# A change to a kernel

A Trainium2 kernel in raw Bass. Each change is traced through the code before it is run; then its result is given, and at the end why.

## The inputs

From the reference program:

~~~python
kernel_name = 'mk_flamingo_gated_d4_seqx_r8_bd17b5'
~~~

The reference program's inputs, by name, type and shape:

~~~text
x: float32 [32, 128, 128]
ctx_1024: float32 [32, 77, 128]
mask_BxSxS2_if1: int32 [32, 128, 77]
g_xattn: float32 [4]
g_ffn: float32 [4]
L0_xattn_W: float32 [128, 256]
L0_xattn_b: float32 [128]
L0_ffn_w_gate: float32 [384, 128]
L0_ffn_w_up: float32 [384, 128]
L0_ffn_w_down: float32 [128, 384]
L1_xattn_in_proj_weight: float32 [384, 128]
L1_xattn_in_proj_bias: float32 [384]
L1_xattn_out_w: float32 [128, 128]
L1_xattn_out_b: float32 [128]
L1_ffn_Wp: float32 [128, 128]
L1_ffn_sim_matrix: float32 [8, 128]
L1_ffn_temperature: float32 []
L1_ffn_W1: float32 [8, 128, 512]
L1_ffn_b1: float32 [8, 512]
L1_ffn_W2: float32 [8, 512, 128]
L1_ffn_b2: float32 [8, 128]
L2_xattn_Wq: float32 [128, 128]
L2_xattn_Wkv: float32 [128, 256]
L2_xattn_Wproj: float32 [128, 128]
L2_xattn_q_gamma: float32 [8]
L2_xattn_k_gamma: float32 [8]
L2_ffn_W1: float32 [128, 512]
L2_ffn_b1: float32 [512]
L2_ffn_quantum_phases: float32 [512]
L2_ffn_quantum_weights_real: float32 [512]
L2_ffn_quantum_weights_imag: float32 [512]
L2_ffn_W2: float32 [512, 128]
L2_ffn_b2: float32 [128]
L3_xattn_Wq: float32 [128, 128]
L3_xattn_Wk: float32 [128, 128]
L3_xattn_Wv: float32 [128, 128]
L3_xattn_Wo: float32 [128, 128]
L3_xattn_bo: float32 [128]
L3_ffn_gate_w: float32 [16, 128]
L3_ffn_Wg: float32 [16, 512, 128]
L3_ffn_Wu: float32 [16, 512, 128]
L3_ffn_Wd: float32 [16, 128, 512]
L3_ffn_Sg: float32 [256, 128]
L3_ffn_Su: float32 [256, 128]
L3_ffn_Sd: float32 [128, 256]
~~~

## The kernel

This version passes the check below. Parts that the changes do not touch are left out, as marked.

~~~python
from contextlib import ExitStack
import concourse.bass as bass
from concourse import mybir
F32 = mybir.dt.float32
BF16 = mybir.dt.bfloat16
I32 = mybir.dt.int32
I16 = mybir.dt.int16
ALU = mybir.AluOpType
ACT = mybir.ActivationFunctionType
X = mybir.AxisListType.X
RMAX = bass.bass_isa.ReduceOp.max
P = 128
D = 128
NT = 32
# ... lines 15 to 34 left out
    def one(self, name):
        self.made.append(self.nc.alloc_semaphore(f"{self.stage}_{name}"))
        return self.made[-1]
# ... lines 38 to 380 left out
def attention(nc, t, d, layer, gate_at, bias_v=False, bias_out=False, masked=False):
    AHEAD = 4
# ... lines 383 to 624 left out
def quantised_ffn(nc, t, d, gate_at, later):
# ... lines 626 to 628 left out
    W = C * BLK
# ... lines 630 to 641 left out
        after = Norm(nc, ctx, t, "l0f_after", Sems(nc, ctx, "l0f_after"), two_blocks(t["stage"]), ("pool", "pool", "pool", "act"), bank=4, chunks=(TB,) * NBLK, like=norm)
# ... lines 643 to 1093 left out
        one, two = t["hots"]
# ... lines 1095 to 1126 left out
def token_layer(nc, u, d, E, K, gate_at, out):
    STEPS, HIGH = 15, 8
    C = 2
    G = TB
# ... lines 1131 to 1136 left out
    W, R, AHEAD = 3, 4, 4
# ... lines 1138 to 1140 left out
    with ExitStack() as ctx:
# ... lines 1142 to 1154 left out
        row_came = [s.one(f"row_came{p}") for p in range(R)]
# ... lines 1156 to 1182 left out
        xg, xgT, gx = sbs("xg", [P, TB, D + E], R), up_sb, ga
# ... lines 1184 to 1224 left out
        def _(pool):
# ... lines 1226 to 1251 left out
            def spot(g, i):
                return bass.IndirectOffsetOnAxis(ap=u["slots"][:, g * TB + i:g * TB + i + 1], axis=0)
            def load_rows(g):
                for i in range(TB):
                    pool.indirect_dma_start(out=xg[g % R][:, i, :], out_offset=None, in_=u["rows"], in_offset=spot(g, i)).then_inc(row_came[g % R], 16)
            def add_rows(g):
                for i in range(TB):
                    pool.indirect_dma_start(out=out_rows, out_offset=spot(g, i), in_=y[g % 2][:, i, :], in_offset=None, compute_op=ALU.add).then_inc(y_added, 16)
# ... lines 1260 to 1262 left out
            for g in range(R):
# ... lines 1264 to 1268 left out
            for g in range(E):
# ... lines 1270 to 1273 left out
                if g + R < E:
                    pool.wait_ge(taken, g + R + 1)
                pause()
                pool.wait_ge(pool_step, R + g + 1)
                add_rows(g)
                if g + R < E:
                    load_rows(g + R)
# ... lines 1281 to 1340 left out
        def _(pe):
# ... lines 1342 to 1403 left out
            def turn_rows(g):
                pe.wait_ge(row_came[g % R], 16 * TB * (g // R + 1))
                if g >= 1:
                    pe.wait_ge(row_kept, g)
                for i in range(TB):
                    ins = pe.transpose(ps[:, 6, i * P:(i + 1) * P], xg[g % R][:, i, 0:D], ident[:])
# ... lines 1410 to 1456 left out
        def _(v):
# ... lines 1458 to 1545 left out
            def weigh(g):
# ... lines 1547 to 1549 left out
                v.scalar_tensor_tensor(y[g % 2], ps[:, 4 + g % 2, :].rearrange("p (i d) -> p i d", d=D), gate,
                                       xg[g % R][:, :, D + g:D + g + 1].broadcast_to([P, TB, D]), ALU.mult, ALU.mult).then_inc(y_ready, 1)
# ... lines 1552 to 1585 left out
def slot_lists(nc, u, stage, E, NG, two_choices):
    G = u["G"]
# ... lines 1588 to 1592 left out
    with ExitStack() as ctx:
# ... lines 1594 to 1621 left out
        W = E * NT
# ... lines 1623 to 1673 left out
        def _(v):
# ... lines 1675 to 1686 left out
            if two_choices:
# ... lines 1688 to 1691 left out
                v.tensor_copy(u["dest"][:], lo[:])
# ... lines 1693 to 1722 left out
def chosen_experts(nc, u, d, stage, E, NG, C):
    G = u["G"]
    GS = G * P
    W = 3
# ... lines 1727 to 1730 left out
    with ExitStack() as ctx:
# ... lines 1732 to 1746 left out
        def _(pool):
            pool.memset(zero[:], 0.0).then_inc(load_step, 1)
            for g in range(NG):
# ... lines 1750 to 1754 left out
                for i in range(G):
                    pool.indirect_dma_start(out=xg[r][:, i, :], out_offset=None, in_=u["rows"],
                                            in_offset=bass.IndirectOffsetOnAxis(ap=u["slots"][:, g * G + i:g * G + i + 1], axis=0)).then_inc(x_came[r], 16)
        @block.sync
        def _(sp):
            def load(g):
                r = g % W
                e = sp.value_load(u["expert_of"][0:1, g:g + 1], min_val=0, max_val=E - 1)
                src = d[f"{stage}_W"][bass.ds(e, 1), :, :].rearrange("e p n -> (e p) n")
# ... lines 1764 to 1795 left out
            def up(g):
                pe.wait_ge(x_kept, g + 1)
                pe.wait_ge(up_came[g % W], 16 * (g // W + 1))
                for c in range(C):
                    if g >= 1:
                        pe.wait_ge(acted, C * (g - 1) + c + 1)
                    pe.matmul(ps[:, c, 0:GS], wu[g % W][:, c * P:(c + 1) * P], xgT[g % 2][:], start=True, stop=True).then_inc(made, 1)
            def down(g):
                pe.wait_ge(acted, C * (g + 1))
                pe.wait_ge(down_came[g % W], 16 * (g // W + 1))
                if g >= 2:
                    pe.wait_ge(y_ready, g - 1)
                for i in range(G):
                    for c in range(C):
                        ins = pe.matmul(ps[:, 4 + g % 2, i * P:(i + 1) * P], h[g % 2][:, c, i * P:(i + 1) * P], wd[g % W][:, c * P:(c + 1) * P],
                                        start=(c == 0), stop=(c == C - 1))
                ins.then_inc(down_made, 1)
            turn(0)
            for g in range(NG):
                up(g)
                if g + 1 < NG:
                    turn(g + 1)
                if g >= 1:
                    down(g - 1)
            down(NG - 1)
        @block.scalar
        def _(sc):
            def keep(g):
                sc.wait_ge(x_turned, g + 1)
                if g >= 2:
                    sc.wait_ge(made, C * (g - 1))
                sc.activation(xgT[g % 2][:], ps[:, 6 + g % 2, 0:GS], ACT.Copy).then_inc(x_kept, 1)
            def gelu(g, c):
                sc.wait_ge(made, C * g + c + 1)
                if c == 0:
                    sc.wait_ge(down_came[g % W], 16 * (g // W + 1))
                    if g >= 2:
                        sc.wait_ge(down_made, g - 1)
                sc.activation(h[g % 2][:, c, :], ps[:, c, 0:GS], ACT.Gelu, bias=wd[g % W][:, C * P + c:C * P + c + 1]).then_inc(acted, 1)
            sc.activation(warm[:], u["eps"][:], ACT.Gelu).then_inc(table_in, 1)
            keep(0)
            for g in range(NG):
                for c in range(C):
                    gelu(g, c)
                if g + 1 < NG:
                    keep(g + 1)
        @block.vector
        def _(v):
            def mask(c):
                p, n = c % 2, c * MT
                v.wait_ge(m_came[p], 16 * (c // 2 + 1))
                if c >= 2:
                    v.wait_ge(m_used[p], 2 * (c // 2))
                v.tensor_scalar(nonzero[p][:], u["maski"][p][:], 0.0, None, ALU.not_equal).then_inc(m_tested[p], 1)
                v.wait_ge(m_tested[p], c // 2 + 1)
                v.tensor_reduce(u["row_any"][:, n:n + MT], nonzero[p][:].rearrange("p (n k) -> p n k", k=KEYS), X, ALU.max).then_inc(m_used[p], 1)
                v.tensor_scalar(u["maskall"][:, n * KEYS:(n + MT) * KEYS], nonzero[p][:], -1.0, -NEG * float(HD) ** 0.5, ALU.add,
                                ALU.mult).then_inc(m_used[p], 1)
            for g in range(NG):
                if g - 1 in MASK_AT:
                    mask(MASK_AT[g - 1])
                v.wait_ge(down_made, g + 1)
                if g >= W:
                    v.wait_ge(y_stored[g % W], 16 * (g // W))
                b2 = wd[g % W][:, C * P + C:C * P + C + D]
                v.tensor_tensor(y[g % W][:], ps[:, 4 + g % 2, 0:GS].rearrange("p (i d) -> p i d", d=D),
                                b2.unsqueeze(1).broadcast_to([P, G, D]), ALU.add).then_inc(y_ready, 1)
def combine_project(nc, t, d, layer, later):
    KB = 352
    NK = NT * KEYS // KB
    R = 8
    with ExitStack() as ctx:
        s = Sems(nc, ctx, layer + "c")
        loads, halved, added, stat, var_ready, rooted, recip, scaled, normed, turned, kept = (
            s.one("loads"), s.one("halved"), s.one("added"), s.one("stat"), s.one("var_ready"), s.one("rooted"), s.one("recip"),
            s.one("scaled"), s.one("normed"), s.one("turned"), s.one("kept"))
        q_made, q_squared, q_summed, q_rooted, q_inverted, q_normed, q_turned, q_kept = (
            s.one("q_made"), s.one("q_squared"), s.one("q_summed"), s.one("q_rooted"), s.one("q_inverted"), s.one("q_normed"),
            s.one("q_turned"), s.one("q_kept"))
        k_made, k_squared, k_kept, k_summed, k_rooted, k_inverted, k_spread, k_normed, v_made, v_kept = (
            s.one("k_made"), s.one("k_squared"), s.one("k_kept"), s.one("k_summed"), s.one("k_rooted"), s.one("k_inverted"),
            s.one("k_spread"), s.one("k_normed"), s.one("v_made"), s.one("v_kept"))
        w_later, kl_made, kl_kept, vl_made, vl_kept = s.one("w_later"), s.one("kl_made"), s.one("kl_kept"), s.one("vl_made"), s.one("vl_kept")
        came = [s.one(f"came{r}") for r in range(R)]
        load_step = s.one("load_step")
        ps, w = t["ps"], t["wstat"]
        def sbs(name, shape, n):
            return [ctx.enter_context(nc.sbuf_tensor(f"{layer}_c_{name}{p}", shape, F32)) for p in range(n)]
        yg, xn, qsq, qn = sbs("yg", [P, 2, D], R), sbs("xn", [P, BLK], 2), sbs("qsq", [P, BLK], 2), sbs("qn", [P, BLK], 2)
        st, mv, rstd, shift = sbs("st", [P, NT, 6], 1)[0], sbs("mv", [P, NT, 2], 1)[0], sbs("rstd", [P, NT], 1)[0], sbs("shift", [P, NT], 1)[0]
        qsum, ksq, kroot = sbs("qsum", [P, NT, HEADS], 1)[0], sbs("ksq", [P, KB], 2), sbs("kroot", [P, KB], 1)[0]
        zero, for_load = (sbs(n, [P, 1], 1)[0] for n in ("zero", "for_load"))
        to_heads, to_features = t["to_heads"], t["to_features"]
        gamma_q, gamma_k = t["cols"][:, 0:1], t["cols"][:, 1:2]
        block = ctx.enter_context(nc.Block())
        tiles = lambda b: range(b * TB, (b + 1) * TB)
        at = lambda b: slice(b * TB, (b + 1) * TB)
        cols = lambda n: slice(n * P, (n + 1) * P)
        @block.sync
        def _(sp):
            sp.dma_start(w[:, 0:512], d[f"{layer}_W"]).then_inc(loads, 16)
            sp.dma_start(t["cols"][:, 0:2], d[f"{layer}_gamma"]).then_inc(loads, 16)
            sp.dma_start(t["w_later"][:], d[f"{later}_W"]).then_inc(w_later, 16)
        @block.gpsimd
        def _(pool):
            pool.memset(zero[:], 0.0).then_inc(load_step, 1)
# ... lines 1902 to 1907 stand in the diff
                    pool.indirect_dma_start(out=yg[n % R][:, c, :], out_offset=None, in_=t["y_rows"],
                                            in_offset=bass.IndirectOffsetOnAxis(ap=t["dest"][:, c * NT + n:c * NT + n + 1], axis=0)).then_inc(came[n % R], 16)
        @block.tensor
        def _(pe):
            pe.wait_ge(loads, 32)
            def key(c):
                if c >= 1:
                    pe.wait_ge(k_kept, c)
                pe.matmul(ps[:, 6, 0:KB], w[:, 128:256], t["ctxT"][:, c * KB:(c + 1) * KB], start=True, stop=True).then_inc(k_made, 1)
            def key_sum(c):
                pe.wait_ge(k_squared, c + 1)
                first = P - HEADS - HEADS * c
                pe.matmul(ps[:, 7, 0:KB], to_heads[:, first:first + P], ksq[c % 2][:], start=(c == 0), stop=(c == NK - 1)).then_inc(k_summed, 1)
            def key_spread(c):
                if c == 0:
                    pe.wait_ge(k_inverted, 1)
                if c >= 2:
                    pe.wait_ge(k_normed, c - 1)
                pe.matmul(ps[:, 6 + c % 2, 0:KB], to_features[:, c, :], kroot[:], start=True, stop=True).then_inc(k_spread, 1)
            def values(b):
                if b >= 1:
                    pe.wait_ge(v_kept, b)
                for i, n in enumerate(tiles(b)):
                    ins = pe.matmul(ps[0:KEYS, 5, i * P:(i + 1) * P], t["ctxT"][:, n * KEYS:(n + 1) * KEYS], w[:, 256:384], start=True, stop=True)
                ins.then_inc(v_made, 1)
            def turn(b):
                pe.wait_ge(normed, b + 1)
                if b >= 2:
                    pe.wait_ge(kept, b - 1)
                for i in range(TB):
                    ins = pe.transpose(ps[:, b % 2, i * P:(i + 1) * P], xn[b % 2][:, i * P:(i + 1) * P], t["ident"][:])
                ins.then_inc(turned, 1)
            def query(b):
                pe.wait_ge(kept, b + 1)
                if b >= 2:
                    pe.wait_ge(q_normed, b - 1)
                for i, n in enumerate(tiles(b)):
                    ins = pe.matmul(ps[:, 2 + b % 2, i * P:(i + 1) * P], t["xnT"][:, cols(n)], w[:, 0:128], start=True, stop=True)
                ins.then_inc(q_made, 1)
            def turn_query(b):
                pe.wait_ge(q_normed, b + 1)
                if b >= 1:
                    pe.wait_ge(q_kept, b)
                for i in range(TB):
                    ins = pe.transpose(ps[:, 4, i * P:(i + 1) * P], qn[b % 2][:, i * P:(i + 1) * P], t["ident"][:])
                ins.then_inc(q_turned, 1)
            def later_key(c):
                if c == 0:
                    pe.wait_ge(w_later, 16)
                    pe.wait_ge(k_normed, NK)
                else:
                    pe.wait_ge(kl_kept, c)
                pe.matmul(ps[:, 6, 0:KB], t["w_later"][:, 128:256], t["ctxT"][:, c * KB:(c + 1) * KB], start=True, stop=True).then_inc(kl_made, 1)
            def later_values(b):
                if b >= 1:
                    pe.wait_ge(vl_kept, b)
                for i, n in enumerate(tiles(b)):
                    ins = pe.matmul(ps[0:KEYS, 7, i * P:(i + 1) * P], t["ctxT"][:, n * KEYS:(n + 1) * KEYS], t["w_later"][:, 256:384], start=True, stop=True)
                ins.then_inc(vl_made, 1)
            for c in range(NK + 1):
                if c < NK:
                    key(c)
                if c >= 1:
                    key_sum(c - 1)
            values(0)
            for c in range(NK):
                key_spread(c)
            for b in range(NBLK):
                turn(b)
                if b >= 1:
                    turn_query(b - 1)
                if b + 1 < NBLK:
                    values(b + 1)
                query(b)
                if b < NK:
                    later_key(b)
                later_values(b)
            turn_query(NBLK - 1)
        @block.scalar
        def _(sc):
            sc.wait_ge(loads, 32)
            def key(c):
                sc.wait_ge(k_made, c + 1)
                if c >= 2:
                    sc.wait_ge(k_summed, c - 1)
                sc.activation(ksq[c % 2][:], ps[:, 6, 0:KB], ACT.Square).then_inc(k_squared, 1)
                sc.activation(t["kT"][:, c * KB:(c + 1) * KB], ps[:, 6, 0:KB], ACT.Copy).then_inc(k_kept, 1)
            def values(b):
                sc.wait_ge(v_made, b + 1)
                sc.activation(t["vall"][:, b * BLK:(b + 1) * BLK], ps[0:KEYS, 5, :], ACT.Copy).then_inc(v_kept, 1)
            def root(b):
                sc.wait_ge(var_ready, TB * (b + 1))
                sc.activation(rstd[:, at(b)], mv[:, at(b), 1], ACT.Sqrt, bias=t["eps_ln"][:]).then_inc(rooted, 1)
            def centre(b):
                sc.wait_ge(scaled, b + 1)
                if b >= 2:
                    sc.wait_ge(turned, b - 1)
                for i, n in enumerate(tiles(b)):
                    ins = sc.activation(xn[b % 2][:, i * P:(i + 1) * P], t["x"][:, cols(n)], ACT.Identity, scale=rstd[:, n:n + 1], bias=shift[:, n:n + 1])
                ins.then_inc(normed, 1)
            def keep(b):
                sc.wait_ge(turned, b + 1)
                sc.activation(t["xnT"][:, b * BLK:(b + 1) * BLK], ps[:, b % 2, :], ACT.Copy).then_inc(kept, 1)
            def square(b):
                sc.wait_ge(q_made, b + 1)
                if b >= 2:
                    sc.wait_ge(q_summed, b - 1)
                sc.activation(qsq[b % 2][:], ps[:, 2 + b % 2, :], ACT.Square).then_inc(q_squared, 1)
            def root_query(b):
                sc.wait_ge(q_summed, b + 1)
                sc.activation(qsum[:, at(b), :], qsum[:, at(b), :], ACT.Sqrt, scale=1.0 / HD, bias=t["eps"][:]).then_inc(q_rooted, 1)
            def keep_query(b):
                sc.wait_ge(q_turned, b + 1)
                sc.activation(t["xnT"][:, b * BLK:(b + 1) * BLK], ps[:, 4, :], ACT.Copy, scale=gamma_q).then_inc(q_kept, 1)
            def later_key(c):
                sc.wait_ge(kl_made, c + 1)
                sc.activation(t["kT_later"][:, c * KB:(c + 1) * KB], ps[:, 6, 0:KB], ACT.Copy).then_inc(kl_kept, 1)
            def later_values(b):
                sc.wait_ge(vl_made, b + 1)
                sc.activation(t["vall_later"][:, b * BLK:(b + 1) * BLK], ps[0:KEYS, 7, :], ACT.Copy).then_inc(vl_kept, 1)
            for c in range(NK):
                key(c)
            sc.wait_ge(k_summed, NK)
            sc.activation(kroot[:], ps[:, 7, 0:KB], ACT.Sqrt, bias=t["eps"][:]).then_inc(k_rooted, 1)
            values(0)
            for b in range(NBLK):
                root(b)
                if b >= 1:
                    root_query(b - 1)
                centre(b)
                keep(b)
                if b + 1 < NBLK:
                    values(b + 1)
                square(b)
                if b >= 1:
                    keep_query(b - 1)
                if b < NK:
                    later_key(b)
                later_values(b)
            root_query(NBLK - 1)
            keep_query(NBLK - 1)
        @block.vector
        def _(v):
            v.wait_ge(loads, 32)
            def add(b):
                for n in tiles(b):
                    v.wait_ge(came[n % R], 32 * (n // R + 1))
                    v.scalar_tensor_tensor(t["x"][:, cols(n)], yg[n % R][:, 0, :], t["share"][:, n:n + 1], t["x"][:, cols(n)],
                                           ALU.mult, ALU.add).then_inc(halved, 1)
                for n in tiles(b):
                    v.wait_ge(halved, n + 1)
                    v.scalar_tensor_tensor(t["x"][:, cols(n)], yg[n % R][:, 1, :], t["share"][:, NT + n:NT + n + 1], t["x"][:, cols(n)],
                                           ALU.mult, ALU.add).then_inc(added, 1)
            def stats(b):
                for n in tiles(b):
                    v.wait_ge(added, n + 1)
                    v.bn_stats(st[:, n, :], t["x"][:, cols(n)]).then_inc(stat, 1)
                for n in tiles(b):
                    v.wait_ge(stat, n + 1)
                    v.bn_aggr(mv[:, n, :], st[:, n, :]).then_inc(var_ready, 1)
            def scales(b):
                v.wait_ge(rooted, b + 1)
                v.reciprocal(rstd[:, at(b)], rstd[:, at(b)]).then_inc(recip, 1)
                v.wait_ge(recip, b + 1)
                v.scalar_tensor_tensor(shift[:, at(b)], mv[:, at(b), 0], -1.0, rstd[:, at(b)], ALU.mult, ALU.mult).then_inc(scaled, 1)
            def sum_query(b):
                v.wait_ge(q_squared, b + 1)
                v.tensor_reduce(qsum[:, at(b), :], qsq[b % 2][:].rearrange("p (n h d) -> p n h d", h=HEADS, d=HD), X, ALU.add).then_inc(q_summed, 1)
            def norm_query(b):
                v.wait_ge(q_rooted, b + 1)
                v.reciprocal(qsum[:, at(b), :], qsum[:, at(b), :]).then_inc(q_inverted, 1)
                v.wait_ge(q_inverted, b + 1)
                if b >= 2:
                    v.wait_ge(q_turned, b - 1)
                v.tensor_tensor(qn[b % 2][:].rearrange("p (h d) -> p h d", d=HD), ps[:, 2 + b % 2, :].rearrange("p (h d) -> p h d", d=HD),
                                qsum[:, at(b), :].rearrange("p n h -> p (n h)").unsqueeze(2).broadcast_to([P, TB * HEADS, HD]), ALU.mult).then_inc(q_normed, 1)
            v.wait_ge(k_rooted, 1)
            v.reciprocal(kroot[:], kroot[:]).then_inc(k_inverted, 1)
            for c in range(NK):
                v.wait_ge(k_spread, c + 1)
                kc = t["kT"][:, c * KB:(c + 1) * KB]
                v.wait_ge(k_kept, c + 1)
                v.scalar_tensor_tensor(kc, kc, gamma_k, ps[:, 6 + c % 2, 0:KB], ALU.mult, ALU.mult).then_inc(k_normed, 1)
            for b in range(NBLK):
                add(b)
                stats(b)
                if b >= 1:
                    sum_query(b - 1)
                scales(b)
                if b >= 1:
                    norm_query(b - 1)
            sum_query(NBLK - 1)
            norm_query(NBLK - 1)
def sine_ffn(nc, t, d, stage, gate_at, w_later):
    C = 4
    K = NBLK * C
    BACK = 9
    RING = 8
    UP = 5
    with ExitStack() as ctx:
        s = Sems(nc, ctx, stage)
        norm = Norm(nc, ctx, t, stage, s, two_blocks(t["stage"]), ("pool", "pool", "pool", "pool"), bank=5, banks=1, ready=True)
        after = Norm(nc, ctx, t, stage + "_after", Sems(nc, ctx, stage + "_after"), lambda n: t["xc"][:, n * P:(n + 1) * P], ("pool", "pool", "act", "dve"),
                     ring=False, chunks=(5 * TB, TB, TB, TB), rows=t["row_any"])
        q_made, q_kept = s.one("q_made"), s.one("q_kept")
        loads, steps, phase_ready, angles, sines, amp_ready = (
            s.one("loads"), s.one("steps"), s.one("phase_ready"), s.one("angles"), s.one("sines"), s.one("amp_ready"))
        made, acted, rounded, angled, sined, combined, done_act, done_vec = (
            s.one(n) for n in ("made", "acted", "rounded", "angled", "sined", "combined", "done_act", "done_vec"))
        down_made, residual, gb_ready, biased = s.one("down_made"), s.one("residual"), s.one("gb_ready"), s.one("biased")
        ps = t["ps"]
        def sbs(name, shape, n):
            return [ctx.enter_context(nc.sbuf_tensor(f"{stage}_sb_{name}{p}", shape, F32)) for p in range(n)]
        w = sbs("w", [P, 2 * C * P + C], 1)[0]
        h, ga, sn = sbs("h", [P, C, BLK], 3), sbs("ga", [P, BLK], RING), sbs("sn", [P, BLK], C)
        b2, gb = sbs("b2", [P, D], 1)[0], sbs("gb", [P, D], 1)[0]
        inp, turns, whole, sc2, tmp = (sbs(n, [P, k * C], 1)[0] for n, k in (("inp", 4), ("turns", 2), ("whole", 2), ("sc2", 2), ("tmp", 1)))
        theta, wr, wi, b1 = (inp[:, k * C:(k + 1) * C] for k in range(4))
        block = ctx.enter_context(nc.Block())
        NCH = len(Norm.CHUNKS)
        def relu_done(k):
            return (done_act if k % 2 == 0 else done_vec), k // 2 + 1
        @block.sync
        def _(sp):
            sp.dma_start(inp[:], d["l2f_phase"]).then_inc(loads, 16)
            sp.dma_start(w[:], d[f"{stage}_W"][0, :, :]).then_inc(loads, 16)
            sp.dma_start(b2[:], d[f"{stage}_b2"].partition_broadcast(P)).then_inc(loads, 16)
        @block.tensor
        def _(pe):
            def up(k):
# ... lines 2138 to 2328 left out
def build(nc, d, out, stages=range(8)):
    with ExitStack() as ctx:
# ... lines 2331 to 2352 left out
        sb("dest", [P, 2 * NT], I32)
# ... lines 2354 to 2486 left out
~~~

## The check

Each version is built for the chip and then run in the instruction-level simulator with its race detector on. The run must end, and the outputs must be finite and agree with the reference within bounds. A version can fail by a data race, a semaphore race, a deadlock, NaN or inf, wrong values, a read of memory that it has not written, or a refusal by the build. The simulator fills memory that was never written with NaN and refuses most reads of bytes that still belong to an earlier tile.

## Change 1, to the kernel above

~~~diff
--- before.py
+++ after.py
@@ -1902,6 +1902,8 @@
             for n in range(NT):
                 if n >= R:
                     pool.wait_ge(added, n - R + 1)
+                if n >= 1:
+                    pool.wait_ge(came[(n - 1) % R], 16 * (2 * ((n - 1) // R) + 1))
                 pool.wait_ge(load_step, n + 1)
                 pool.tensor_tensor(for_load[:], zero[:], zero[:], ALU.add).then_inc(load_step, 1)
                 for c in range(2):
~~~

### Trace

1. The diff has one hunk, in `combine_project`'s gpsimd block, inside `for n in range(NT)`. For n >= 1 it adds `pool.wait_ge(came[(n - 1) % R], 16 * (2 * ((n - 1) // R) + 1))`. It stands after the wait on `added` and before the wait on `load_step`. No buffer, bank, shape or increment changes. The semaphores touched are the eight `came[r]`, with R = 8 and NT = 32.

2. Increments of `came[r]`: `for c in range(2):` issues two `pool.indirect_dma_start(out=yg[n % R][:, c, :], ...)`, each ending in `.then_inc(came[n % R], 16)`. One trip adds 32. The existing reader is `v.wait_ge(came[n % R], 32 * (n // R + 1))`, the full total of a trip.

3. Values of the new wait:
   - n = 1: `came[0]` >= 16, while trip 0 brings 32.
   - n = 8: `came[7]` >= 16.
   - n = 9: `came[0]` >= 48, where trip 0 left 32 and trip 8 brings it to 64.
   - n = 17: `came[0]` >= 80.
   - n = 31: `came[6]` >= 112, with trip 30 ending at 128.

   Every threshold lies halfway through the pair of trip n-1.

4. Can it hang? At n = 1 both gathers of trip 0 are already issued ahead of the wait on the same queue, and they will bring `came[0]` to 32. At n = 9 the gathers of trip 8 are issued, and 48 lies below 64. At n = 31 the value 112 lies below 128. The wait asks only for DMAs issued earlier. The wait on `added` at n = 8 needs `added` >= 1. Vector's `add(0)` covers four tiles (TB*P is BLK, and a bank of 512 columns holds it). Those are tiles 0..3, whose gathers were issued earlier. Vector gains no wait on anything later. There is no cycle.

5. Is the base value fixed when a pair starts? Before trip 8, pool waits `added` >= 1. The first `added` increment follows vector's wait `came[0]` >= 32, so `came[0]` is exactly 32 when trip 8's pair is issued. The same holds at trip 16 with `added` >= 9, which follows `came[0]` >= 64. Increments of different trips therefore do not mix, and this part closes.

6. Which increment meets the new wait within one trip? At n = 1 the c = 0 and c = 1 gathers of trip 0 are both in flight, issued back to back with no wait between them. Either may finish first. The Trainium skill, on DMA, states that a DMA's engines finish independently, and that nothing orders DMAs across the 16 engines. It also warns that when two DMAs in flight share one semaphore, a wait for the first's count can pass on the second's early completions. So `came[0]` >= 16 can be met by the c = 0 gather, by the c = 1 gather, or by a mixture of +1 steps from both. Issue order on the pool queue does not decide it.

7. Is there another line that orders the pair? Between the two gathers there is only the loop over c. The `tensor_tensor` into `for_load` and the `load_step` wait stand before both. Nothing closes the question: the wait is met by different increments. It recurs at each n from 1 to 31.

8. Does data depend on that ambiguous wait? After it, pool writes `for_load` and gathers into `yg[n % R]`. At n = 9 that is `yg[1]`, whose reuse is guarded by `added` >= 2, which follows vector's reads of both halves of `yg[1]`. Vector still reads only after the full 32 per trip, so no stale or unwritten bytes are consumed and the values would agree. The race lies in the semaphore rather than in memory.

9. Neighbours on pool: `load_step` >= n + 1 still follows the memset and n adds, one increment each, so its count is unchanged. The new line uses no new operand, and `came` is defined before the block. Index (n - 1) % R stays in 0..7.

10. Weighing: no deadlock, no memory hazard and no change of values. The one fault is the half-total wait on a semaphore fed by two unordered gathers. It is met first at n = 1 with `came[0]` >= 16, and it exists on every schedule. The check runs with its race detector on and counts a semaphore race as a failure. The forecast is a semaphore race. The remaining doubt is whether the detector treats two gathers on one pool queue as ordered, in which case the version would pass.

Verdict before the run: it fails with a semaphore race (chance of passing: 20 in 100).

### Result

The version failed with a semaphore race.

~~~text
SemaphoreRace: Pool (I-8028) waits for semaphore $134 l2xc_came0 >= 16, which can be met by Pool (I-8023) (incremented it to 16) and also by Pool (I-8026) (incremented it to 32): on hardware the wait may pass after either.
~~~

## Trying a fix

Step 6 found it: I-8028 is the added wait at n = 1 for `came0` >= 16, and I-8023 and I-8026 are the unordered gathers of trip 0. The repair must count both, hence 32 per trip, which keeps the added pacing.

~~~diff
--- before.py
+++ after.py
@@ -1904,5 +1904,5 @@
                     pool.wait_ge(added, n - R + 1)
                 if n >= 1:
-                    pool.wait_ge(came[(n - 1) % R], 16 * (2 * ((n - 1) // R) + 1))
+                    pool.wait_ge(came[(n - 1) % R], 32 * ((n - 1) // R + 1))
                 pool.wait_ge(load_step, n + 1)
                 pool.tensor_tensor(for_load[:], zero[:], zero[:], ALU.add).then_inc(load_step, 1)
~~~

At n = 1 the wait needs 32, so both gathers of trip 0 must finish in either order. The next pair on `came[0]` is issued by pool at n = 8, after this wait, so it cannot meet it. At n = 31 the threshold is 128, exactly what trip 30 reaches, and its gathers are already issued, so no deadlock appears. Vector's counts are unchanged. A fault in left-out lines is the small remaining risk. Chance of passing: 96 in 100.

The patched version passed the check.

The pass confirms the patched wait, which the detector accepts; the version was not run on a chip. The patch cures the race but adds more order than needed: the c = 1 gather of trip n - 1 can no longer be in flight when trip n is issued, an overlap the half total allowed. "The repair must count both" is too strong: a separate semaphore for the c = 0 gathers would also do.

## Why change 1 failed

With DMAs in flight on a semaphore, a wait below their full total is safe only if the increment it leaves uncounted is ordered after the wait or after the increments it counts. Nothing orders the two gathers of a trip, as the Trainium skill's DMA page supports. Before the change, vector's `32 * (n // R + 1)` counted both, and `added` guarded the reuse of `yg`. Both still stand, so by the code values on a chip would not be harmed (not run).

The trace in hindsight. The forecast was right, and steps 6 and 7 decided it. The message settles the doubt left in step 10, whether two gathers on one pool queue count as ordered: the checker does not order them. Recounted: the thresholds 16, 48, 80 and 112 at n = 1, 9, 17 and 31 sit 16 below the trip totals 32, 64, 96 and 128; the patched version waits for those totals. Step 8's finding that no data hangs on the wait agrees with the code; no run shows values for the failing version.

To carry over. When a wait is added on a semaphore that two DMAs in flight both increment, check whether its threshold is their full total; a partial count names neither, so wait for the full total or, where one DMA is to be singled out, give each its own semaphore.
